# Row-by-row aggregation products with a full-bank moving operand, and the per-row accumulate, finish and store path that follows them

A Trainium2 kernel in raw Bass, reviewed for correctness before it was run.

## The reference

~~~python
import numpy as np
import jax
import jax.numpy as jnp
def _softmax(x, axis=-1):
    return jax.nn.softmax(x, axis=axis)
def _gelu(x):
    return jax.nn.gelu(x, approximate=True)
def _silu(x):
    return jax.nn.silu(x)
def _sigmoid(x):
    return jax.nn.sigmoid(x)
def _layernorm(x, axis=-1, eps=1e-05):
    m = jnp.mean(x, axis=axis, keepdims=True)
    v = jnp.var(x, axis=axis, keepdims=True)
    return (x - m) / jnp.sqrt(v + eps)
def _scatter_add(tgt, idx, src, axis=0):
    return tgt.at[idx].add(src)
def _segment_sum(src, seg, n):
    return jax.ops.segment_sum(src, seg, n)
kernel_name = 'mk_adj_preln_d1_adj_r2_12e606'
def setup_inputs(seed: int=0):
    np.random.seed(seed)
    _w = jnp.asarray
    def _rec_inputs():
        import jax
        import jax.numpy as jnp
        _gk = jax.random.key(seed)
        x = -0.0002928 + 1 * jax.random.normal(jax.random.fold_in(_gk, 1), (4096, 256), jnp.float32)
        _w = (1.0 + jnp.arange(4096, dtype=jnp.float32)) ** (-0.5)
        _w = _w / _w.mean()
        _pij = jnp.clip(0.00195312 * _w[:, None] * _w[None, :], 0.0, 1.0)
        _a = jax.random.uniform(jax.random.fold_in(_gk, 2), (4096, 4096)) < _pij
        _af = _a.astype(jnp.float32)
        adj = _af
        return (x, adj)
    x, adj = _rec_inputs()
    def _L0_gnn_setup():
        import jax, jax.numpy as jnp
        import numpy as np
        SIZE_U = 2048
        SIZE_V = 2048
        N = SIZE_U + SIZE_V
        C_IN = 256
        C_OUT = 256
        EDGE_P = 0.005
        LEAKY_SLOPE = 0.01
        def _xavier_uniform(key, shape):
            fan_in, fan_out = shape
            lim = float(np.sqrt(6.0 / (fan_in + fan_out)))
            return jax.random.uniform(key, shape, jnp.float32, minval=-lim, maxval=lim)
        key = jax.random.key(seed)
        k1, k2, k3, k4 = jax.random.split(key, 4)
        x = jax.random.normal(k1, (N, C_IN), jnp.float32)
        adj = (jax.random.uniform(k2, (N, N)) < EDGE_P).astype(jnp.float32)
        weightr = _xavier_uniform(k3, (C_IN, C_OUT))
        weightd = _xavier_uniform(k4, (C_IN, C_OUT))
        bias = jnp.zeros((C_OUT,), jnp.float32)
        return {'x': x, 'adj': adj, 'weightr': weightr, 'weightd': weightd, 'bias': bias}
    _L0_gnn_all = _L0_gnn_setup()
    _L0_gnn_in = {k: v for k, v in _L0_gnn_all.items() if k in ('weightr', 'weightd', 'bias')}
    del _L0_gnn_all
    return {'x': x, 'adj': adj, 'L0_gnn_weightr': _L0_gnn_in['weightr'], 'L0_gnn_weightd': _L0_gnn_in['weightd'], 'L0_gnn_bias': _L0_gnn_in['bias']}
def reference(x, adj, L0_gnn_weightr, L0_gnn_weightd, L0_gnn_bias):
    import jax
    import jax.numpy as jnp
    def _L0_gnn_ref(x, adj, weightr, weightd, bias):
        import jax, jax.numpy as jnp
        import numpy as np
        SIZE_U = 2048
        SIZE_V = 2048
        N = SIZE_U + SIZE_V
        C_IN = 256
        C_OUT = 256
        EDGE_P = 0.005
        LEAKY_SLOPE = 0.01
        def _xavier_uniform(key, shape):
            fan_in, fan_out = shape
            lim = float(np.sqrt(6.0 / (fan_in + fan_out)))
            return jax.random.uniform(key, shape, jnp.float32, minval=-lim, maxval=lim)
        A = adj + jnp.eye(N, dtype=adj.dtype)
        deg = A.sum(axis=1)
        dinv = jnp.where(deg > 0, jax.lax.rsqrt(deg), 0.0)
        A = A * dinv[:, None] * dinv[None, :]
        R = x[:SIZE_U] @ weightr
        D = x[SIZE_U:] @ weightd
        h = jnp.concatenate([R, D], axis=0)
        out = A @ h + bias
        return jax.nn.leaky_relu(out, negative_slope=LEAKY_SLOPE)
    h = jnp.maximum(_layernorm(x, axis=-1), 0.0)
    x = x + _L0_gnn_ref(h, adj, L0_gnn_weightr, L0_gnn_weightd, L0_gnn_bias)
    return x
_drawn_inputs = setup_inputs
def setup_inputs(seed=0):
    import zlib
    import numpy as np
    out = dict(_drawn_inputs(seed))
    spreads = {'L0_gnn_bias': (0.0, 0.1)}
    factors = {}
    for name, (base, spread) in spreads.items():
        noise = np.random.default_rng([zlib.crc32(name.encode()), seed]).standard_normal(out[name].shape)
        drawn = base * np.exp(spread * noise) if base else spread * noise
        out[name] = jnp.asarray(drawn.astype(out[name].dtype))
    for name, factor in factors.items():
        out[name] = (out[name] * factor).astype(out[name].dtype)
    return out
~~~

## The kernel before

This version passed the check below.

~~~python
from contextlib import ExitStack
import concourse.bass as bass
from concourse import mybir
F32 = mybir.dt.float32
F16 = mybir.dt.float16
F8 = mybir.dt.float8e4
U32 = mybir.dt.uint32
I32 = mybir.dt.int32
U8 = mybir.dt.uint8
ALU = mybir.AluOpType
ACT = mybir.ActivationFunctionType
AX_X = mybir.AxisListType.X
RMAX = bass.bass_isa.ReduceOp.max
P = 128
LANES = 4
EPS = 1e-5
SLOPE = 0.01
DEG_FLOOR = 2.0 ** -100
EXP_MASK = 0x7F800000
RING = 6
HALVES = 2
H_RATE = 1
FILL, OVER = 0.8, 1.8
REST_FIRST = 4
G_FIRST = 3
G_LAG = 1
LOAD_US, BLOCK_US = 6.6, 0.216
EARLY, LEAST = 12, 2
STAGES = 4
def h_slot(q):
    return 1 + q // H_RATE
def g_slot(u):
    return max(2 * u + 2, G_FIRST)
def plan_products(tiles):
    quads, pairs = tiles // LANES, tiles // 2
    own = {p: LANES // 2 * (p // (LANES // 2)) for p in range(pairs)}
    todo = {p: list(range(own[p], pairs)) for p in range(pairs)}
    slots, clock = [], 0.0
    for t in range(tiles + 2):
        items = []
        clock = max(clock, LOAD_US * t) + 0.9
        for q in range(quads):
            if t == h_slot(q):
                items += [("X", q, 0), ("X", q, 1)] + [("H", q - 1, 0), ("H", q - 1, 1)] * (q > 0)
                clock += 4.5
        if t == h_slot(quads - 1) + 1:
            items += [("H", quads - 1, 0), ("H", quads - 1, 1)]
            clock += 3.5
        p = (t - 3) // 2
        if t % 2 == 1 and p >= 0 and own[p]:
            items.append(("M", p, list(range(own[p]))))
            clock += 4 * own[p] * BLOCK_US
        while t < tiles:
            ready = [(len([u for u in us if g_slot(u) + G_LAG <= t]), -p) for p, us in todo.items() if 2 * p + 3 <= t]
            n, p = max(ready, default=(0, 0))
            late = clock > LOAD_US * (t + FILL) and (items or clock > LOAD_US * (t + OVER))
            if n < (1 if t < EARLY else LEAST) or late:
                break
            us, todo[-p] = todo[-p][:n], todo[-p][n:]
            items.append(("M", -p, us))
            clock += 4 * n * BLOCK_US
        slots.append(items)
    rest = sorted((p for p in todo if todo[p]), key=lambda p: -len(todo[p]))
    rest = rest[:REST_FIRST] + rest[:REST_FIRST - 1:-1]
    return slots, [("M", p, todo[p]) for p in rest]
def gnn_layer(nc, x, adj, weightr, weightd, bias, out):
    N, C = x.shape
    TILES = N // P
    QUADS = TILES // LANES
    PAIRS = TILES // 2
    WORDS = N // LANES // P
    KC = C // P
    HALF = N // HALVES
    assert C == 2 * P and WORDS == QUADS and N % (LANES * P) == 0
    x_q = x.rearrange("(q w b) c -> q w b c", w=P, b=LANES)
    out_q = out.rearrange("(q w b) c -> q w b c", w=P, b=LANES)
    adj_q = adj.rearrange("(q w b) m -> q w b m", w=P, b=LANES)
    slots, rest = plan_products(TILES)
    ring_items = [it for s in slots for it in s] + rest
    bank_of, evac_count, seen = [], [], {"act": 0, "dve": 0}
    for n, it in enumerate(ring_items):
        who = "dve" if it[0] == "M" else "act"
        seen[who] += 1
        bank_of.append(n % RING)
        evac_count.append((who, seen[who]))
    sums = [n for n, it in enumerate(ring_items) if it[0] == "M"]
    last_sum = {ring_items[n][1]: k for k, n in enumerate(sums)}
    row_item = {}
    for k, n in enumerate(sums):
        row_item.setdefault(ring_items[n][1], k)
    with ExitStack() as ctx:
        def sb(name, shape, dt):
            return ctx.enter_context(nc.sbuf_tensor(name, shape, dt))
        def sem(name):
            return ctx.enter_context(nc.semaphore(name))
        stage = sb("stage", [P, STAGES, HALF], F32)
        adj8 = sb("adj8", [P, 2, N], F8)
        upper_words = sum(LANES * (QUADS - q) for q in range(QUADS))
        upper = sb("upper", [P, upper_words, P], U32)
        lower = sb("lower", [P, 2, 2, QUADS - 1, P], U32)
        acc = sb("acc", [P, TILES, C], F32)
        gq = sb("gq", [P, QUADS, LANES * C], F32)
        centre = sb("centre", [P, LANES, C], F32)
        hT = sb("hT", [P, 2, 2, KC, P], F32)
        w_sb = sb("w_sb", [P, 2, KC, C], F32)
        ident = sb("ident", [P, P], F32)
        bias_sb = sb("bias_sb", [P, C], F32)
        differs = sb("differs", [P, HALF], U8)
        stats = sb("stats", [P, LANES, 6], F32)
        meanvar = sb("meanvar", [P, TILES, 2], F32)
        rowsum = sb("rowsum", [P, TILES, HALVES], F32)
        bad = sb("bad", [P, TILES * HALVES], F32)
        deg = sb("deg", [P, TILES], F32)
        mask = sb("mask", [P, TILES], F32)
        zin = sb("zin", [P, 2, 2], F32)
        zrec = sb("zrec", [P, 2, 2], F32)
        zroot = sb("zroot", [P, 2, 2], F32)
        znew = sb("znew", [P, 2, 2], F32)
        dinv_out = sb("dinv_out", [P, TILES], F32)
        c_in = sb("c_in", [P, TILES], F32)
        scale = sb("scale", [P, 6], F32)
        verdict = sb("verdict", [P, 4], F32)
        general_flag = sb("general_flag", [P, 1], I32)
        def first_word(t):
            q = t // LANES
            return sum(LANES * (QUADS - k) for k in range(q)) + (t % LANES) * (QUADS - q)
        def words(t, J0, J1):
            q = t // LANES
            if J1 <= q:
                return lower[:, (t // 2) % 2, t % 2, J0:J1, :]
            return upper[:, first_word(t) + J0 - q:first_word(t) + J1 - q, :]
        def weights8(t, J, b):
            w = words(t, J, J + 1).rearrange("p o m -> p (o m)")
            return w.bitcast(F8).rearrange("p (m b) -> p m b", b=LANES)[:, :, b]
        def part16(u, part):
            at = (u % 2) * 2 * C
            return gq[:, u // 2, at:at + 2 * C].bitcast(F16)[:, part * 2 * C:(part + 1) * 2 * C]
        tr = ctx.enter_context(nc.psum_tensor("tr", [P, 2, 4, P], F32))
        ring = ctx.enter_context(nc.psum_tensor("ring", [P, RING, 2 * C], F32))
        w_in = sem("w_in")
        bias_in = sem("bias_in")
        x_in = [sem(f"x_in{q}") for q in range(QUADS)]
        adj_in = [sem(f"adj_in{k}") for k in range(STAGES)]
        xres_in = [sem(f"xres_in{q}") for q in range(QUADS)]
        ident_ready = sem("ident_ready")
        pool_step = sem("pool_step")
        wmax_ready = sem("wmax_ready")
        wmax_all = sem("wmax_all")
        scale_ready = sem("scale_ready")
        cast_done = sem("cast_done")
        check_done = sem("check_done")
        adj_turned = sem("adj_turned")
        words_ready = sem("words_ready")
        mean_ready = sem("mean_ready")
        centred = sem("centred")
        h_turned = sem("h_turned")
        h_made = sem("h_made")
        act_evac = sem("act_evac")
        sums_made = sem("sums_made")
        sums_added = sem("sums_added")
        zrec_ready = sem("zrec_ready")
        root_warm = sem("root_warm")
        root_ready = sem("root_ready")
        acc_ready = sem("acc_ready")
        high_ready = sem("high_ready")
        g_ready = sem("g_ready")
        verdict_ready = sem("verdict_ready")
        verdict_all = sem("verdict_all")
        flag_ready = sem("flag_ready")
        out_ready = sem("out_ready")
        out_done = sem("out_done")
        dve_step = sem("dve_step")
        gen_x_in = sem("gen_x_in")
        gen_relu_ready = sem("gen_relu_ready")
        gen_h_turned = sem("gen_h_turned")
        gen_hT_ready = sem("gen_hT_ready")
        gen_h_made = sem("gen_h_made")
        gen_g_ready = sem("gen_g_ready")
        gen_adj_in = sem("gen_adj_in")
        gen_turned = sem("gen_turned")
        gen_adjT_ready = sem("gen_adjT_ready")
        gen_sum_made = sem("gen_sum_made")
        gen_y_ready = sem("gen_y_ready")
        gen_stored = sem("gen_stored")
        gen_step = sem("gen_step")
        spare = upper[:].rearrange("p n m -> p (n m)").bitcast(F32)
        gen_g = spare[:, 0:TILES * C].rearrange("p (t c) -> p t c", c=C)
        gen_x, gen_relu, gen_y, gen_hT = [spare[:, (TILES + k) * C:(TILES + k + 1) * C] for k in range(4)]
        gen_adj = stage[:].rearrange("p s m -> p (s m)")[:, 0:N]
        gen_adjT = hT[:].rearrange("p e a k m -> p (e a k m)").rearrange("p (s m) -> p s m", s=2)
        def x_again(q):
            flat = stage[:].rearrange("p s m -> p (s m)")
            return flat[:, q * LANES * C:(q + 1) * LANES * C].rearrange("p (b c) -> p b c", b=LANES)
        finish_order = sorted(last_sum, key=lambda p: last_sum[p])
        def hw_count(q):
            return max(evac_count[n][1] for n, it in enumerate(ring_items) if it[0] == "H" and it[1] == q)
        def pair(p):
            return acc[:, 2 * p:2 * p + 2, :].rearrange("p b c -> p (b c)")
        def adj_is_general(eng):
            return eng.value_load(general_flag[0:1, 0:1], min_val=0, max_val=1) > 0
        def rows_of(dram, q, b):
            return dram[bass.ds(q, 1), :, b, :].rearrange("o w m -> (o w) m")
        block = ctx.enter_context(nc.Block())
        @block.sync
        def _(sp):
            for n in range(TILES * HALVES):
                t, h = n // HALVES, n % HALVES
                if n >= STAGES:
                    sp.wait_ge(cast_done, n - STAGES + 1)
                    sp.wait_ge(check_done, n - STAGES + 1)
                sp.dma_start(stage[:, n % STAGES, :],
                             adj_q[t // LANES, :, t % LANES, h * HALF:(h + 1) * HALF]).then_inc(adj_in[n % STAGES], 16)
                for q in range(QUADS):
                    if n == max(0, HALVES * (h_slot(q) - 2) + 1):
                        sp.dma_start(acc[:, LANES * q:LANES * (q + 1), :], x_q[q]).then_inc(x_in[q], 16)
                if n == 1:
                    sp.dma_start(w_sb[:, 0], weightr.rearrange("(k p) c -> p k c", p=P)).then_inc(w_in, 16)
                    sp.dma_start(w_sb[:, 1], weightd.rearrange("(k p) c -> p k c", p=P)).then_inc(w_in, 16)
            sp.dma_start(bias_sb[:], bias.rearrange("(o c) -> o c", o=1).broadcast_to([P, C])).then_inc(bias_in, 16)
            sp.wait_ge(cast_done, TILES * HALVES)
            sp.wait_ge(check_done, TILES * HALVES)
            for q in range(QUADS):
                sp.dma_start(x_again(q), x_q[q]).then_inc(xres_in[q], 16)
            for n, p in enumerate(finish_order):
                sp.wait_ge(out_ready, n + 1)
                q, r = p // 2, p % 2
                sp.dma_start(out_q[q, :, 2 * r:2 * r + 2, :], acc[:, 2 * p:2 * p + 2, :]).then_inc(out_done, 16)
            sp.wait_ge(out_done, 16 * PAIRS)
        @block.gpsimd
        def _(pool):
            nc.gpsimd.memset(ident[:], 0.0).then_inc(pool_step, 1)
            pool.wait_ge(pool_step, 1)
            nc.gpsimd.affine_select(out=ident[:], in_=ident[:], compare_op=ALU.not_equal, fill=1.0, base=0,
                                    pattern=[[-1, P]], channel_multiplier=1).then_inc(ident_ready, 1)
            pool_steps = [1]
            def step(ins):
                pool_steps[0] += 1
                ins.then_inc(pool_step, 1)
                pool.wait_ge(pool_step, pool_steps[0])
            def centre_rows(q):
                pool.wait_ge(mean_ready, q + 1)
                if q:
                    pool.wait_ge(h_turned, 2 * q)
                for b in range(LANES):
                    i = LANES * q + b
                    ins = nc.gpsimd.tensor_scalar(centre[:, b, :], acc[:, i, :], -1.0, meanvar[:, i, 0:1],
                                                  ALU.mult, ALU.add)
                ins.then_inc(centred, 1)
            def roots(u):
                i0, i1 = 2 * u, 2 * u + 2
                pool.wait_ge(root_ready, u + 1)
                if u == 0:
                    pool.wait_ge(scale_ready, 1)
                step(nc.gpsimd.tensor_tensor(znew[:], zroot[:], zroot[:], ALU.mult))
                step(nc.gpsimd.tensor_tensor(znew[:], znew[:], zin[:], ALU.mult))
                step(nc.gpsimd.tensor_scalar(znew[:], znew[:], -0.5, 1.5, ALU.mult, ALU.add))
                step(nc.gpsimd.tensor_tensor(znew[:], znew[:], zroot[:], ALU.mult))
                nc.gpsimd.tensor_tensor(dinv_out[:, i0:i1], znew[:, 0, :], mask[:, i0:i1], ALU.mult)
                step(nc.gpsimd.tensor_tensor(c_in[:, i0:i1], znew[:, 1, :], mask[:, i0:i1], ALU.mult))
                nc.gpsimd.tensor_scalar(dinv_out[:, i0:i1], dinv_out[:, i0:i1], scale[:, 4:5], 0.0, ALU.mult, ALU.add)
                step(nc.gpsimd.tensor_scalar(c_in[:, i0:i1], c_in[:, i0:i1], scale[:, 3:4], 0.0, ALU.mult, ALU.add))
            def scaled_rows(u):
                if u % 2 == 0:
                    pool.wait_ge(act_evac, hw_count(u // 2))
                    pool.wait_ge(centred, u // 2 + 1)
                for i in (2 * u, 2 * u + 1):
                    b = i % LANES
                    ins = nc.gpsimd.tensor_scalar(acc[:, i, :], gq[:, u // 2, b * C:(b + 1) * C], c_in[:, i:i + 1],
                                                  0.0, ALU.mult, ALU.add)
                ins.then_inc(acc_ready, 1)
            def low_part(u):
                pool.wait_ge(high_ready, u + 1)
                pool.wait_ge(acc_ready, u + 1)
                nc.gpsimd.tensor_tensor(part16(u, 1), pair(u), part16(u, 0), ALU.subtract).then_inc(g_ready, 1)
            for t in range(TILES + 1):
                if t == 0:
                    centre_rows(0)
                    pool.wait_ge(wmax_ready, 1)
                    nc.gpsimd.partition_all_reduce(scale[:, 1:2], scale[:, 0:1], P, RMAX).then_inc(wmax_all, 1)
                mine = [u for u in range(PAIRS) if g_slot(u) == t]
                for u in mine:
                    roots(u)
                    scaled_rows(u)
                    if u == mine[-1]:
                        for k in range(1, QUADS):
                            if t == h_slot(k) - 1:
                                centre_rows(k)
                    low_part(u)
                if not mine:
                    for k in range(1, QUADS):
                        if t == h_slot(k) - 1:
                            centre_rows(k)
            pool.wait_ge(verdict_ready, 1)
            nc.gpsimd.partition_all_reduce(verdict[:, 3:4], verdict[:, 2:3], P, RMAX).then_inc(verdict_all, 1)
        @block.scalar
        def _(act):
            ring_at = [0]
            def cast(t, h):
                n = HALVES * t + h
                act.wait_ge(adj_in[n % STAGES], 16 * (n // STAGES + 1))
                if t >= 2:
                    act.wait_ge(adj_turned, 2 * (t - 1))
                    act.wait_ge(check_done, HALVES * (t - 2) + h + 1)
                nc.scalar.activation(adj8[:, t % 2, h * HALF:(h + 1) * HALF], stage[:, n % STAGES, :], ACT.Copy,
                                     accum_out=rowsum[:, t, h:h + 1], saturate=False).then_inc(cast_done, 1)
            def take_words(t, bank):
                act.wait_ge(adj_turned, 2 * t + bank + 1)
                J0, J1, q = 4 * bank, 4 * bank + 4, t // LANES
                if bank == 0 and t % 2 == 0 and t // 2 - 2 >= 2:
                    act.wait_ge(sums_made, row_item[t // 2 - 2] + 1)
                cuts = sorted({J0, min(max(q, J0), J1), J1})
                ins = None
                for a, b in zip(cuts, cuts[1:]):
                    ins = nc.scalar.copy(words(t, a, b), tr[:, bank, a - J0:b - J0, :].bitcast(U32))
                ins.then_inc(words_ready, 1)
            def evacuate(item):
                kind, q, e = item
                n = ring_at[0]
                bank = ring[:, n % RING, :]
                if kind == "X":
                    act.wait_ge(h_turned, 2 * q + e + 1)
                    if q >= 1:
                        act.wait_ge(h_made, 2 * (q - 1) + e + 1)
                    nc.scalar.activation(hT[:, e].rearrange("p a k m -> p (a k m)"), bank, ACT.Relu,
                                         scale=-1.0).then_inc(act_evac, 1)
                else:
                    act.wait_ge(h_made, 2 * q + e + 1)
                    nc.scalar.copy(gq[:, q, e * 2 * C:(e + 1) * 2 * C], bank).then_inc(act_evac, 1)
            def slot(t, items):
                if t < TILES:
                    cast(t, 0)
                if 1 <= t <= TILES:
                    take_words(t - 1, 0)
                if t < TILES:
                    cast(t, 1)
                for u in range(PAIRS):
                    if t == g_slot(u):
                        act.wait_ge(zrec_ready, u + 1)
                        if u:
                            act.wait_ge(acc_ready, u)
                        nc.scalar.activation(zroot[:], zrec[:], ACT.Sqrt).then_inc(root_ready, 1)
                if 1 <= t <= TILES:
                    take_words(t - 1, 1)
                for it in items:
                    if it[0] != "M":
                        evacuate(it)
                    ring_at[0] += 1
            act.wait_ge(ident_ready, 1)
            nc.scalar.activation(zroot[:, 0, 0:1], ident[:, 0:1], ACT.Sqrt).then_inc(root_warm, 1)
            act.wait_ge(root_warm, 1)
            for t in range(TILES + 1):
                slot(t, slots[t - 1] if t >= 1 else [])
            act.wait_ge(flag_ready, 1)
            with act.If(adj_is_general(act)):
                act.wait_ge(out_done, 16 * PAIRS)
                for w in range(2):
                    with act.Fori(w * QUADS // 2, (w + 1) * QUADS // 2) as q:
                        for b in range(LANES):
                            act.dma_start(gen_x, rows_of(x_q, q, b)).then_inc(gen_x_in, 16)
                            act.wait_ge(gen_relu_ready, q * LANES + (b + 1))
                with act.Fori(0, QUADS) as q:
                    for b in range(LANES):
                        act.dma_start(gen_adj, rows_of(adj_q, q, b)).then_inc(gen_adj_in, 16)
                        act.dma_start(gen_x, rows_of(x_q, q, b)).then_inc(gen_adj_in, 16)
                        act.wait_ge(gen_y_ready, q * LANES + (b + 1))
                        act.dma_start(rows_of(out_q, q, b), gen_y).then_inc(gen_stored, 16)
                        act.wait_ge(gen_stored, q * (16 * LANES) + 16 * (b + 1))
        @block.vector
        def _(dve):
            steps = [0]
            def step(ins):
                steps[0] += 1
                ins.then_inc(dve_step, 1)
                dve.wait_ge(dve_step, steps[0])
            def check(t, h):
                n = HALVES * t + h
                dve.wait_ge(cast_done, n + 1)
                if n:
                    dve.wait_ge(check_done, n)
                nc.vector.scalar_tensor_tensor(out=differs[:], in0=stage[:, n % STAGES, :], scalar=0.0,
                                               in1=adj8[:, t % 2, h * HALF:(h + 1) * HALF], op0=ALU.add,
                                               op1=ALU.not_equal, accum_out=bad[:, n:n + 1]).then_inc(check_done, 1)
            def norm(q):
                dve.wait_ge(x_in[q], 16)
                if q:
                    dve.wait_ge(mean_ready, q)
                for b in range(LANES):
                    ins = nc.vector.bn_stats(stats[:, b, :], acc[:, LANES * q + b, :])
                step(ins)
                for b in range(LANES):
                    ins = nc.vector.bn_aggr(meanvar[:, LANES * q + b, :], stats[:, b, :])
                ins.then_inc(mean_ready, 1)
            def degrees(u):
                i0, i1 = 2 * u, 2 * u + 2
                dve.wait_ge(cast_done, HALVES * i1)
                step(nc.vector.scalar_tensor_tensor(out=deg[:, i0:i1], in0=rowsum[:, i0:i1, 0], scalar=1.0,
                                                    in1=rowsum[:, i0:i1, 1], op0=ALU.add, op1=ALU.add))
                nc.vector.tensor_scalar(mask[:, i0:i1], deg[:, i0:i1], 0.0, None, ALU.is_gt)
                step(nc.vector.tensor_scalar(zin[:, 0, :], deg[:, i0:i1], DEG_FLOOR, None, ALU.max))
                dve.wait_ge(mean_ready, u // 2 + 1)
                step(nc.vector.scalar_tensor_tensor(out=zin[:, 1, :], in0=meanvar[:, i0:i1, 1], scalar=EPS,
                                                    in1=zin[:, 0, :], op0=ALU.add, op1=ALU.mult))
                nc.vector.reciprocal(zrec[:], zin[:]).then_inc(zrec_ready, 1)
            def high_part(u):
                dve.wait_ge(acc_ready, u + 1)
                nc.vector.tensor_copy(part16(u, 0), pair(u)).then_inc(high_ready, 1)
            sums_at = [0]
            def add_sums():
                k = sums_at[0]
                sums_at[0] += 1
                n = sums[k]
                p = ring_items[n][1]
                dve.wait_ge(sums_made, k + 1)
                dve.wait_ge(g_ready, p + 1)
                if k:
                    dve.wait_ge(sums_added, k)
                nc.vector.tensor_tensor(pair(p), pair(p), ring[:, bank_of[n], :], ALU.add).then_inc(sums_added, 1)
                if last_sum[p] == k:
                    finish(p, k)
            def finish(p, k):
                if p == finish_order[0]:
                    dve.wait_ge(bias_in, 16)
                dve.wait_ge(sums_added, k + 1)
                for i in (2 * p, 2 * p + 1):
                    ins = nc.vector.scalar_tensor_tensor(out=acc[:, i, :], in0=acc[:, i, :],
                                                         scalar=dinv_out[:, i:i + 1], in1=bias_sb[:],
                                                         op0=ALU.mult, op1=ALU.add)
                step(ins)
                step(nc.vector.scalar_tensor_tensor(out=pair(p), in0=pair(p), scalar=SLOPE, in1=pair(p),
                                                    op0=ALU.mult, op1=ALU.max))
                dve.wait_ge(xres_in[p // 2], 16)
                again = x_again(p // 2)[:, 2 * (p % 2):2 * (p % 2) + 2, :].rearrange("p b c -> p (b c)")
                nc.vector.tensor_tensor(pair(p), pair(p), again, ALU.add).then_inc(out_ready, 1)
            check(0, 0)
            norm(0)
            dve.wait_ge(w_in, 32)
            nc.vector.tensor_reduce(scale[:, 0:1], w_sb[:].rearrange("p a k c -> p (a k c)"), AX_X, ALU.max,
                                    apply_absolute_value=True).then_inc(wmax_ready, 1)
            check(0, 1)
            dve.wait_ge(wmax_all, 1)
            step(nc.vector.tensor_scalar(scale[:, 2:3].bitcast(U32), scale[:, 1:2].bitcast(U32), EXP_MASK, None,
                                         ALU.bitwise_and))
            step(nc.vector.tensor_scalar(scale[:, 2:3], scale[:, 2:3], 2.0 ** -60, 2.0 ** 60, ALU.max, ALU.min))
            step(nc.vector.reciprocal(scale[:, 3:4], scale[:, 2:3]))
            step(nc.vector.tensor_scalar(scale[:, 3:4], scale[:, 3:4], 64.0, None, ALU.mult))
            nc.vector.tensor_scalar(scale[:, 4:5], scale[:, 2:3], 1.0 / 64.0, None, ALU.mult).then_inc(scale_ready, 1)
            due, at = {}, 0
            for t, items in enumerate(slots):
                for it in items:
                    if it[0] == "M":
                        at = max(at, t + 1, 2 * it[1] + 3)
                        due.setdefault(at, []).append(it)
            for t in range(TILES + 2):
                makes = [u for u in range(PAIRS) if g_slot(u) == t]
                if makes:
                    degrees(makes[0])
                if 0 < t < TILES:
                    check(t, 0)
                mine = due.get(t, [])
                for _ in mine[:len(mine) // 2]:
                    add_sums()
                for k in range(1, QUADS):
                    if t == h_slot(k) - 1:
                        norm(k)
                if 0 < t < TILES:
                    check(t, 1)
                for u in makes:
                    if u != makes[0]:
                        degrees(u)
                    high_part(u)
                for _ in mine[len(mine) // 2:]:
                    add_sums()
                if t == TILES:
                    dve.wait_ge(check_done, TILES * HALVES)
                    nc.vector.tensor_reduce(verdict[:, 0:1], bad[:], AX_X, ALU.max)
                    step(nc.vector.tensor_reduce(verdict[:, 1:2], deg[:], AX_X, ALU.min))
                    step(nc.vector.tensor_scalar(verdict[:, 1:2], verdict[:, 1:2], 1.0, None, ALU.is_lt))
                    nc.vector.tensor_tensor(verdict[:, 2:3], verdict[:, 0:1], verdict[:, 1:2],
                                            ALU.max).then_inc(verdict_ready, 1)
            while sums_at[0] < len(sums):
                add_sums()
                if sums_at[0] == len(sums) - 2:
                    dve.wait_ge(verdict_all, 1)
                    nc.vector.tensor_scalar(general_flag[:], verdict[:, 3:4], 0.0, None, ALU.is_gt).then_inc(flag_ready, 1)
            dve.wait_ge(flag_ready, 1)
            with dve.If(adj_is_general(dve)):
                nc.vector.tensor_scalar(c_in[:], c_in[:], scale[:, 4:5], None, ALU.mult).then_inc(gen_step, 1)
                nc.vector.tensor_scalar(dinv_out[:], dinv_out[:], scale[:, 3:4], None, ALU.mult).then_inc(gen_step, 1)
                dve.wait_ge(gen_step, 2)
                for w in range(2):
                    with dve.Fori(w * QUADS // 2, (w + 1) * QUADS // 2) as q:
                        for b in range(LANES):
                            i = q * LANES + b
                            dve.wait_ge(gen_x_in, q * (16 * LANES) + 16 * (b + 1))
                            nc.vector.tensor_scalar(gen_relu, gen_x, meanvar[:, bass.ds(i, 1), 0], 0.0,
                                                    ALU.subtract, ALU.max).then_inc(gen_relu_ready, 1)
                            dve.wait_ge(gen_h_turned, i + 1)
                            nc.vector.tensor_copy(gen_hT, ring[:, 0, 0:C]).then_inc(gen_hT_ready, 1)
                            dve.wait_ge(gen_h_made, i + 1)
                            nc.vector.tensor_scalar(gen_g[:, bass.ds(i, 1), :].rearrange("p o c -> p (o c)"),
                                                    ring[:, 1, 0:C], c_in[:, bass.ds(i, 1)], None,
                                                    ALU.mult).then_inc(gen_g_ready, 1)
                with dve.Fori(0, QUADS) as q:
                    for b in range(LANES):
                        i = q * LANES + b
                        for k in range(TILES // 4):
                            dve.wait_ge(gen_turned, i * (TILES // 4) + (k + 1))
                            nc.vector.tensor_copy(gen_adjT[:, k % 2, :], ring[:, k % 2, :]).then_inc(gen_adjT_ready, 1)
                        dve.wait_ge(gen_sum_made, i + 1)
                        dve.wait_ge(gen_adj_in, q * (32 * LANES) + 32 * (b + 1))
                        nc.vector.tensor_tensor(gen_y, gen_g[:, bass.ds(i, 1), :].rearrange("p o c -> p (o c)"),
                                                ring[:, 2, 0:C], ALU.add).then_inc(gen_step, 1)
                        dve.wait_ge(gen_step, i * 3 + 3)
                        nc.vector.scalar_tensor_tensor(out=gen_y, in0=gen_y, scalar=dinv_out[:, bass.ds(i, 1)],
                                                       in1=bias_sb[:], op0=ALU.mult, op1=ALU.add).then_inc(gen_step, 1)
                        dve.wait_ge(gen_step, i * 3 + 4)
                        nc.vector.scalar_tensor_tensor(out=gen_y, in0=gen_y, scalar=SLOPE, in1=gen_y,
                                                       op0=ALU.mult, op1=ALU.max).then_inc(gen_step, 1)
                        dve.wait_ge(gen_step, i * 3 + 5)
                        nc.vector.tensor_tensor(gen_y, gen_y, gen_x, ALU.add).then_inc(gen_y_ready, 1)
        @block.tensor
        def _(pe):
            ring_at = [0]
            def turn_adj(t):
                for bank in range(2):
                    if bank == 0:
                        pe.wait_ge(cast_done, HALVES * t + 1)
                    else:
                        pe.wait_ge(cast_done, HALVES * t + 2)
                    if t:
                        pe.wait_ge(words_ready, 2 * (t - 1) + bank + 1)
                    for k in range(4):
                        J = 4 * bank + k
                        ins = pe.transpose(tr[:, bank, k, :],
                                           adj8[:, t % 2, J * LANES * P:(J + 1) * LANES * P].bitcast(F32), ident[:])
                    ins.then_inc(adj_turned, 1)
            def item(it):
                n = ring_at[0]
                ring_at[0] += 1
                bank = ring[:, bank_of[n], :]
                if n >= RING:
                    who, count = evac_count[n - RING]
                    pe.wait_ge(act_evac if who == "act" else sums_added, count)
                if it[0] == "X":
                    _, q, e = it
                    pe.wait_ge(centred, q + 1)
                    for a in range(2):
                        for k in range(KC):
                            at = (a * KC + k) * P
                            ins = pe.transpose(bank[:, at:at + P], centre[:, 2 * e + a, k * P:(k + 1) * P], ident[:])
                    ins.then_inc(h_turned, 1)
                elif it[0] == "H":
                    _, q, e = it
                    if q == 0:
                        pe.wait_ge(w_in, 32)
                    pe.wait_ge(act_evac, evac_count[ring_items.index(("X", q, e))][1])
                    w = 0 if q < QUADS // 2 else 1
                    for a in range(2):
                        for k in range(KC):
                            ins = pe.matmul(bank[:, a * C:(a + 1) * C], hT[:, e, a, k, :], w_sb[:, w, k, :],
                                            start=(k == 0), stop=(k == KC - 1))
                    ins.then_inc(h_made, 1)
                else:
                    _, p, us = it
                    pe.wait_ge(words_ready, 2 * (2 * p + 1) + 2)
                    pe.wait_ge(g_ready, us[-1] + 1)
                    for a in range(2):
                        for u in us:
                            for b in range(2):
                                for part in range(2):
                                    ins = pe.matmul(bank[:, a * C:(a + 1) * C],
                                                    weights8(2 * p + a, u // 2, 2 * (u % 2) + b),
                                                    part16(u, part)[:, b * C:(b + 1) * C],
                                                    start=(u == us[0] and b == 0 and part == 0),
                                                    stop=(u == us[-1] and b == 1 and part == 1))
                    ins.then_inc(sums_made, 1)
            pe.wait_ge(ident_ready, 1)
            for t, items in enumerate(slots):
                if t < TILES:
                    turn_adj(t)
                for it in items:
                    item(it)
            for it in rest:
                item(it)
            pe.wait_ge(flag_ready, 1)
            with pe.If(adj_is_general(pe)):
                pe.wait_ge(sums_added, len(sums))
                for w in range(2):
                    with pe.Fori(w * QUADS // 2, (w + 1) * QUADS // 2) as q:
                        for b in range(LANES):
                            i = q * LANES + b
                            pe.wait_ge(gen_relu_ready, i + 1)
                            for k in range(KC):
                                ins = pe.transpose(ring[:, 0, k * P:(k + 1) * P], gen_relu[:, k * P:(k + 1) * P],
                                                   ident[:])
                            ins.then_inc(gen_h_turned, 1)
                            pe.wait_ge(gen_hT_ready, i + 1)
                            for k in range(KC):
                                ins = pe.matmul(ring[:, 1, 0:C], gen_hT[:, k * P:(k + 1) * P], w_sb[:, w, k, :],
                                                start=(k == 0), stop=(k == KC - 1))
                            ins.then_inc(gen_h_made, 1)
                pe.wait_ge(gen_g_ready, TILES)
                with pe.Fori(0, QUADS) as q:
                    for b in range(LANES):
                        i = q * LANES + b
                        pe.wait_ge(gen_adj_in, q * (32 * LANES) + 32 * (b + 1))
                        for k in range(TILES // 4 + 1):
                            if k < TILES // 4:
                                if k >= 2:
                                    pe.wait_ge(gen_adjT_ready, i * (TILES // 4) + (k - 1))
                                cols = gen_adj[:, k * 4 * P:(k + 1) * 4 * P].rearrange("p (w j) -> p j w", j=4)
                                for j in range(4):
                                    ins = pe.transpose(ring[:, k % 2, j * P:(j + 1) * P], cols[:, j, :], ident[:])
                                ins.then_inc(gen_turned, 1)
                            if k >= 1:
                                pe.wait_ge(gen_adjT_ready, i * (TILES // 4) + k)
                                for j in range(4):
                                    ins = pe.matmul(ring[:, 2, 0:C], gen_adjT[:, (k - 1) % 2, j * P:(j + 1) * P],
                                                    gen_g[:, 4 * (k - 1) + j, :], start=(k == 1 and j == 0),
                                                    stop=(k == TILES // 4 and j == 3))
                        ins.then_inc(gen_sum_made, 1)
_INS = ["x", "adj", "L0_gnn_weightr", "L0_gnn_weightd", "L0_gnn_bias"]
_OUT = ((4096, 256), "float32")
def kernel(**inputs):
    import numpy as _np
    import concourse.bacc as _bacc
    from concourse import mybir as _mybir
    from concourse.bass_utils import run_bass_kernel_spmd as _run
    nc = _bacc.Bacc("TRN2", target_bir_lowering=False, num_devices=1)
    arrays, args = {}, []
    for name in _INS:
        a = _np.ascontiguousarray(inputs[name])
        arrays[f"in_{name}_dram"] = a
        args.append(nc.dram_tensor(f"in_{name}_dram", a.shape, _mybir.dt.from_np(a.dtype), kind="ExternalInput").ap())
    dt = _mybir.dt.from_np(_np.dtype(_OUT[1]))
    args.append(nc.dram_tensor("out_0_dram", _OUT[0], dt, kind="ExternalOutput").ap())
    gnn_layer(nc, *args)
    r = _run(nc, [arrays], core_ids=[0])
    return r.results[0]["out_0_dram"]
~~~

## The change

For products over five or more column pairs, the change treats the two row tiles of a pair as separate ring items. Each adjacency weight block then multiplies the high and low fp16 halves of g in one 512-column matmul, so weights are loaded once instead of twice. VectorE adds the two half-banks into the accumulator row. The last product is always split, so rows are finished and stored individually and the tail after the final matmul is shorter.

~~~diff
--- before.py
+++ after.py
@@ -18,18 +18,23 @@
 DEG_FLOOR = 2.0 ** -100
 EXP_MASK = 0x7F800000
 RING = 6
 HALVES = 2
-H_RATE = 1
 FILL, OVER = 0.8, 1.8
 REST_FIRST = 4
 G_FIRST = 3
 G_LAG = 1
 LOAD_US, BLOCK_US = 6.6, 0.216
 EARLY, LEAST = 12, 2
 STAGES = 4
+WIDE = 5
+BOTH = (0, 1)
+def one_by_one(item, wide=WIDE):
+    if item[0] != "M" or len(item[2]) < wide:
+        return [item]
+    return [item[:3] + ((a,),) for a in BOTH]
 def h_slot(q):
-    return 1 + q // H_RATE
+    return 1 + q
 def g_slot(u):
     return max(2 * u + 2, G_FIRST)
 def plan_products(tiles):
     quads, pairs = tiles // LANES, tiles // 2
@@ -47,23 +52,24 @@
             items += [("H", quads - 1, 0), ("H", quads - 1, 1)]
             clock += 3.5
         p = (t - 3) // 2
         if t % 2 == 1 and p >= 0 and own[p]:
-            items.append(("M", p, list(range(own[p]))))
+            items.append(("M", p, list(range(own[p])), BOTH))
             clock += 4 * own[p] * BLOCK_US
         while t < tiles:
             ready = [(len([u for u in us if g_slot(u) + G_LAG <= t]), -p) for p, us in todo.items() if 2 * p + 3 <= t]
             n, p = max(ready, default=(0, 0))
             late = clock > LOAD_US * (t + FILL) and (items or clock > LOAD_US * (t + OVER))
             if n < (1 if t < EARLY else LEAST) or late:
                 break
             us, todo[-p] = todo[-p][:n], todo[-p][n:]
-            items.append(("M", -p, us))
+            items.append(("M", -p, us, BOTH))
             clock += 4 * n * BLOCK_US
-        slots.append(items)
+        slots.append([row for it in items for row in one_by_one(it)])
     rest = sorted((p for p in todo if todo[p]), key=lambda p: -len(todo[p]))
-    rest = rest[:REST_FIRST] + rest[:REST_FIRST - 1:-1]
-    return slots, [("M", p, todo[p]) for p in rest]
+    rest = [("M", p, todo[p], BOTH) for p in rest[:REST_FIRST] + rest[:REST_FIRST - 1:-1]]
+    rest = [row for it in rest[:-1] for row in one_by_one(it)] + one_by_one(rest[-1], 0)
+    return slots, rest
 def gnn_layer(nc, x, adj, weightr, weightd, bias, out):
     N, C = x.shape
     TILES = N // P
     QUADS = TILES // LANES
@@ -83,12 +89,16 @@
         seen[who] += 1
         bank_of.append(n % RING)
         evac_count.append((who, seen[who]))
     sums = [n for n, it in enumerate(ring_items) if it[0] == "M"]
-    last_sum = {ring_items[n][1]: k for k, n in enumerate(sums)}
+    last_sum = {(ring_items[n][1], a): k for k, n in enumerate(sums) for a in ring_items[n][3]}
+    finishes = [(k, ring_items[n][1], [a for a in BOTH if last_sum[ring_items[n][1], a] == k])
+                for k, n in enumerate(sums)]
+    finishes = [f for f in finishes if f[2]]
     row_item = {}
     for k, n in enumerate(sums):
-        row_item.setdefault(ring_items[n][1], k)
+        if ring_items[n][2][0] == 0:
+            row_item[ring_items[n][1]] = k
     with ExitStack() as ctx:
         def sb(name, shape, dt):
             return ctx.enter_context(nc.sbuf_tensor(name, shape, dt))
         def sem(name):
@@ -117,9 +127,9 @@
         zroot = sb("zroot", [P, 2, 2], F32)
         znew = sb("znew", [P, 2, 2], F32)
         dinv_out = sb("dinv_out", [P, TILES], F32)
         c_in = sb("c_in", [P, TILES], F32)
-        scale = sb("scale", [P, 6], F32)
+        scale = sb("scale", [P, 5], F32)
         verdict = sb("verdict", [P, 4], F32)
         general_flag = sb("general_flag", [P, 1], I32)
         def first_word(t):
             q = t // LANES
@@ -134,8 +144,12 @@
             return w.bitcast(F8).rearrange("p (m b) -> p m b", b=LANES)[:, :, b]
         def part16(u, part):
             at = (u % 2) * 2 * C
             return gq[:, u // 2, at:at + 2 * C].bitcast(F16)[:, part * 2 * C:(part + 1) * 2 * C]
+        def parts16(u, b):
+            at = (u % 2) * 2 * C
+            return gq[:, u // 2, at:at + 2 * C].bitcast(F16).rearrange("p (part b c) -> p part b c", part=2,
+                                                                       b=2)[:, :, b, :]
         tr = ctx.enter_context(nc.psum_tensor("tr", [P, 2, 4, P], F32))
         ring = ctx.enter_context(nc.psum_tensor("ring", [P, RING, 2 * C], F32))
         w_in = sem("w_in")
         bias_in = sem("bias_in")
@@ -190,13 +204,14 @@
         gen_adjT = hT[:].rearrange("p e a k m -> p (e a k m)").rearrange("p (s m) -> p s m", s=2)
         def x_again(q):
             flat = stage[:].rearrange("p s m -> p (s m)")
             return flat[:, q * LANES * C:(q + 1) * LANES * C].rearrange("p (b c) -> p b c", b=LANES)
-        finish_order = sorted(last_sum, key=lambda p: last_sum[p])
         def hw_count(q):
             return max(evac_count[n][1] for n, it in enumerate(ring_items) if it[0] == "H" and it[1] == q)
         def pair(p):
             return acc[:, 2 * p:2 * p + 2, :].rearrange("p b c -> p (b c)")
+        def rows_of_pair(p, rows):
+            return acc[:, 2 * p + rows[0]:2 * p + rows[-1] + 1, :].rearrange("p b c -> p (b c)")
         def adj_is_general(eng):
             return eng.value_load(general_flag[0:1, 0:1], min_val=0, max_val=1) > 0
         def rows_of(dram, q, b):
             return dram[bass.ds(q, 1), :, b, :].rearrange("o w m -> (o w) m")
@@ -220,13 +235,14 @@
             sp.wait_ge(cast_done, TILES * HALVES)
             sp.wait_ge(check_done, TILES * HALVES)
             for q in range(QUADS):
                 sp.dma_start(x_again(q), x_q[q]).then_inc(xres_in[q], 16)
-            for n, p in enumerate(finish_order):
+            for n, (_, p, rows) in enumerate(finishes):
                 sp.wait_ge(out_ready, n + 1)
-                q, r = p // 2, p % 2
-                sp.dma_start(out_q[q, :, 2 * r:2 * r + 2, :], acc[:, 2 * p:2 * p + 2, :]).then_inc(out_done, 16)
-            sp.wait_ge(out_done, 16 * PAIRS)
+                i0, i1 = 2 * p + rows[0], 2 * p + rows[-1] + 1
+                b0 = i0 % LANES
+                sp.dma_start(out_q[p // 2, :, b0:b0 + i1 - i0, :], acc[:, i0:i1, :]).then_inc(out_done, 16)
+            sp.wait_ge(out_done, 16 * len(finishes))
         @block.gpsimd
         def _(pool):
             nc.gpsimd.memset(ident[:], 0.0).then_inc(pool_step, 1)
             pool.wait_ge(pool_step, 1)
@@ -351,9 +367,9 @@
             for t in range(TILES + 1):
                 slot(t, slots[t - 1] if t >= 1 else [])
             act.wait_ge(flag_ready, 1)
             with act.If(adj_is_general(act)):
-                act.wait_ge(out_done, 16 * PAIRS)
+                act.wait_ge(out_done, 16 * len(finishes))
                 for w in range(2):
                     with act.Fori(w * QUADS // 2, (w + 1) * QUADS // 2) as q:
                         for b in range(LANES):
                             act.dma_start(gen_x, rows_of(x_q, q, b)).then_inc(gen_x_in, 16)
@@ -408,30 +424,38 @@
             def add_sums():
                 k = sums_at[0]
                 sums_at[0] += 1
                 n = sums[k]
-                p = ring_items[n][1]
+                _, p, _, rows = ring_items[n]
+                bank = ring[:, bank_of[n], :]
                 dve.wait_ge(sums_made, k + 1)
                 dve.wait_ge(g_ready, p + 1)
                 if k:
                     dve.wait_ge(sums_added, k)
-                nc.vector.tensor_tensor(pair(p), pair(p), ring[:, bank_of[n], :], ALU.add).then_inc(sums_added, 1)
-                if last_sum[p] == k:
-                    finish(p, k)
-            def finish(p, k):
-                if p == finish_order[0]:
+                at = rows_of_pair(p, rows)
+                if len(rows) == 1:
+                    step(nc.vector.tensor_tensor(at, at, bank[:, 0:C], ALU.add))
+                    nc.vector.tensor_tensor(at, at, bank[:, C:2 * C], ALU.add).then_inc(sums_added, 1)
+                else:
+                    nc.vector.tensor_tensor(at, at, bank, ALU.add).then_inc(sums_added, 1)
+                for complete in finishes:
+                    if complete[0] == k:
+                        finish(*complete)
+            def finish(k, p, rows):
+                if k == finishes[0][0]:
                     dve.wait_ge(bias_in, 16)
                 dve.wait_ge(sums_added, k + 1)
-                for i in (2 * p, 2 * p + 1):
+                for i in range(2 * p + rows[0], 2 * p + rows[-1] + 1):
                     ins = nc.vector.scalar_tensor_tensor(out=acc[:, i, :], in0=acc[:, i, :],
                                                          scalar=dinv_out[:, i:i + 1], in1=bias_sb[:],
                                                          op0=ALU.mult, op1=ALU.add)
                 step(ins)
-                step(nc.vector.scalar_tensor_tensor(out=pair(p), in0=pair(p), scalar=SLOPE, in1=pair(p),
-                                                    op0=ALU.mult, op1=ALU.max))
+                at = rows_of_pair(p, rows)
+                step(nc.vector.scalar_tensor_tensor(out=at, in0=at, scalar=SLOPE, in1=at, op0=ALU.mult, op1=ALU.max))
                 dve.wait_ge(xres_in[p // 2], 16)
-                again = x_again(p // 2)[:, 2 * (p % 2):2 * (p % 2) + 2, :].rearrange("p b c -> p (b c)")
-                nc.vector.tensor_tensor(pair(p), pair(p), again, ALU.add).then_inc(out_ready, 1)
+                b0 = 2 * (p % 2) + rows[0]
+                again = x_again(p // 2)[:, b0:b0 + len(rows), :].rearrange("p b c -> p (b c)")
+                nc.vector.tensor_tensor(at, at, again, ALU.add).then_inc(out_ready, 1)
             check(0, 0)
             norm(0)
             dve.wait_ge(w_in, 32)
             nc.vector.tensor_reduce(scale[:, 0:1], w_sb[:].rearrange("p a k c -> p (a k c)"), AX_X, ALU.max,
@@ -560,20 +584,25 @@
                             ins = pe.matmul(bank[:, a * C:(a + 1) * C], hT[:, e, a, k, :], w_sb[:, w, k, :],
                                             start=(k == 0), stop=(k == KC - 1))
                     ins.then_inc(h_made, 1)
                 else:
-                    _, p, us = it
+                    _, p, us, rows = it
                     pe.wait_ge(words_ready, 2 * (2 * p + 1) + 2)
                     pe.wait_ge(g_ready, us[-1] + 1)
-                    for a in range(2):
-                        for u in us:
-                            for b in range(2):
+                    columns = [(u, b) for u in us for b in range(2)]
+                    if len(rows) == 1:
+                        for u, b in columns:
+                            ins = pe.matmul(bank, weights8(2 * p + rows[0], u // 2, 2 * (u % 2) + b), parts16(u, b),
+                                            start=((u, b) == columns[0]), stop=((u, b) == columns[-1]))
+                    else:
+                        for a in rows:
+                            for u, b in columns:
                                 for part in range(2):
                                     ins = pe.matmul(bank[:, a * C:(a + 1) * C],
                                                     weights8(2 * p + a, u // 2, 2 * (u % 2) + b),
                                                     part16(u, part)[:, b * C:(b + 1) * C],
-                                                    start=(u == us[0] and b == 0 and part == 0),
-                                                    stop=(u == us[-1] and b == 1 and part == 1))
+                                                    start=((u, b) == columns[0] and part == 0),
+                                                    stop=((u, b) == columns[-1] and part == 1))
                     ins.then_inc(sums_made, 1)
             pe.wait_ge(ident_ready, 1)
             for t, items in enumerate(slots):
                 if t < TILES:
~~~

## The check

The check is the build for the chip, then a run in the instruction-level simulator with its race detector on. The run must end, and the outputs must be finite and agree with the reference within bounds. The ways it can end:

A. it passes
B. a data race: two accesses to the same memory (SBUF, PSUM or DRAM) that nothing orders, a PSUM bank conflict among them
C. a semaphore race: a wait that different increments can meet, or an increment or clear that is not ordered with a wait and can change what the wait sees
D. deadlock or hang: instructions wait on each other for ever, whether the build finds the cycle, the simulator stops, or the run times out
E. NaN or inf turns up in an output or on the way
F. wrong values: finite, but they differ from the reference by more than the check allows
G. a read of memory that was never written or still holds another tile's data, or an access out of bounds
H. the build refuses the kernel: no space, an operand or instruction that the hardware rules do not allow, or a check of the builder such as low-precision accumulation
I. the chip stops the program with an error

## The review, before the run

**Operand layout (least trusted place).** The new call is `pe.matmul(bank, weights8(...), parts16(u, b), ...)`. `bank` is [128, 512] and `parts16` is [128, 2, 256].
- The element counts agree: 2·256 = 512 fp32, exactly one 2 KiB bank. The Trainium skill's TensorE page gives 512 moving columns as the limit.
- The rearrange `(part b c)` over 1024 fp16 values puts part at stride 512 and b at stride 256. That matches `part16(u, part)[:, b*C:(b+1)*C]`.
- The output is 2-D and the moving operand 3-D. A builder that insists on equal shapes rather than equal free sizes would refuse it. Nothing shown says it does.

**PSUM accumulation.** A one-row item owns its bank. `start` is set only on `columns[0]`, whose 512 columns cover the whole bank, and every later matmul writes the same columns. Two-row items keep the former order: group a=0 finishes before a=1 starts.

**Ring reuse.** `bank_of` and `evac_count` are built from the list after splitting, and ACT's `ring_at` walks the same slots. A one-row item does two DVE adds but increments `sums_added` once, on the second. The first goes through `step`, which waits for completion. Both reads of the bank are therefore done before `pe.wait_ge(... sums_added, count)` lets PE overwrite it. The second add's read of `at` is ordered by the same `step`.

**`lower` double buffer.** ACT's `take_words` waits for `row_item[t // 2 - 2] + 1`. Own products of p = 6..15 have 6 to 14 entries and are now split.
- The new `row_item` assignment keeps the last item with `us[0] == 0`, which is row 1, so both rows have been read before the overwrite.
- For p ≥ 2 only the own item starts at 0, because `todo[p]` starts at `own[p]` ≥ 2.

**Deadlock.** If a slot held more than six items, PE in slot t could wait for DVE iteration t+1.
- That iteration needs ACT slot t+1: casts, `take_words(t, ·)` and the roots.
- Those need `turn_adj(t)`, which precedes slot t's items, and the own product in `slots[t-1]`, which is earlier in PE order.
- X and H items stand first in a slot. ACT evacuates them without waiting for DVE's sums of that slot.
- `high_part` waits only for `acc_ready`, which Pool makes before any `centre_rows` of the same iteration that might wait on PE.
- Every wait points to an earlier item, so there is no cycle.

**Finish too early?** `finish` waits for `xres_in`, which needs all checks done. u = 15 has `g_slot` 32, plus lag 33, so it never fits `t < tiles`. Every pair keeps u = 15 for `rest`, so each `last_sum[p, a]` falls in the final while loop, after all checks.

**Counts.** `finishes` has one entry per completing k, with rows [0, 1], [0] or [1].
- `out_ready` gets one increment per entry, and SP waits `n + 1` in the same order.
- Both `out_done` waits became `16 * len(finishes)`, at most 512.
- The bias wait uses `finishes[0][0]`.
- The flag is written at `len(sums) - 2`, which the loop reaches because `rest` has at least 17 items.

**Indices.** The output uses `b0 = i0 % LANES` with `acc[:, i0:i1]`. The residual uses `2*(p%2) + rows[0]`. For p = 3, row 1 this gives tile 7, quad 1, b = 3 in both. While row 0 is being stored, DVE writes only row 1, which is different bytes.

**Tuple shapes.** X and H remain 3-tuples; M items are 4-tuples everywhere they are unpacked. `one_by_one` tests `item[0] != "M"` before `len`. `ring_items.index(("X", q, e))` still matches.

**Other.** `scale` shrinks to 5 columns and only columns 0..4 are used. `H_RATE` has no remaining use. SBUF and PSUM sizes do not grow.

**Numerics.** High and low products accumulate in separate fp32 columns and are added one after the other. This is at least as accurate as mixing them in one accumulator. The inputs are 0/1, so the fp8 weights are exact and the general branch stays untaken.

Chances: A 88%, B 2%, C 1%, D 3%, E 0.5%, F 2%, G 0.5%, H 2.5%, I 0.5%.
Forecast: A

## The result

The version passed the check.

## Which parts matter

Each of these was run through the same check:

- the change without its part at lines 429 to 575 (from `step(nc.vector.scalar_tensor_tensor(out=pair(p), in0=pair(p), scalar=S`) of the kernel before: was refused by the build ("ValueError: too many values to unpack (expected 3) /   line 660, in kernel: gnn_layer(nc, *args) /   line 544, in gnn_layer: @block.tensor")

## Why

The pass shows that this build and run raised no error, race or wrong value. The reasons below are read from the code except where a run is named, and every slip named is not run unless stated otherwise.

**Item format.** One run decides this point. With the part at lines 429 to 575 left out, the build stopped with "ValueError: too many values to unpack (expected 3)" in the tensor block. The planner already emitted four-field M items, while PE still had `_, p, us = it`. The full change has `_, p, us, rows = it`. That run never reached the simulator, so it says nothing about ordering or values.

**Full-bank product.** `parts16(u, b)` is [128, 2, 256], or 512 columns, and `bank` is 512 fp32. The build accepted a 3-D moving operand against a 2-D output. `start` is set only on `columns[0]`, which covers every column that later matmuls add to. In the two-row form, row 0's group is complete before row 1's `start`. Had rows become the inner loop, that `start` would have cleared row 0's written bits and its next matmul would have overwritten the partial sum. The Trainium skill's PSUM page describes this clearing over a whole bank. It also says a VectorE instruction can take only one tensor from PSUM, so both half-banks cannot be folded in a single add of the two. The code adds them in two instructions instead.

**Two adds, one increment.** `step(nc.vector.tensor_tensor(at, at, bank[:, 0:C], ALU.add))` waits for the first add before the second reads `at`. Only the second carries `.then_inc(sums_added, 1)`. `evac_count` also counts one per item, so PE's `pe.wait_ge(act_evac if who == "act" else sums_added, count)` passes after both reads of the bank. Incrementing on both adds would let PE write a bank that VectorE had not finished reading. Leaving out the `step` would leave the read of `at` with no wait behind its write.

**`lower` reuse.** Pairs p and p+2 share a buffer. `row_item` now keeps the last item whose first column is 0, which is row 1 for a split own product. ACT's wait therefore covers both rows. Keeping `setdefault` would have covered only row 0, but would not clearly have broken the kernel. The own product of p stands in slot 2p+3, and `take_words(2p+4, 0)` also waits on `adj_turned` from `turn_adj(2p+4)`, which PE issues after it.

**Waiting in a circle.** In PE code order, `turn_adj(t)` precedes slot t's items. VectorE sums the M items among them in iteration t+1 at the earliest. If PE stalls inside slot t for a ring bank, the casts and word copies that VectorE's iteration t+1 needs ask nothing of PE beyond `turn_adj(t)` and earlier work, which PE has already issued.

**Finish and store.** `g_slot(15)` is 32, and with `G_LAG` it needs t of at least 33, while the planner adds from `todo` only for `t < tiles`. Every pair therefore keeps column pair 15 for `rest`, and no `finish` runs before the checks that `xres_in` depends on. `finishes` is one list in `k` order, used by VectorE and SP alike, and both `out_done` waits use `16 * len(finishes)`. The last product always splits, so there are at least 17 stores. The old `16 * PAIRS` = 256 could have been met with a store still in flight.

**Not settled.** No output shows how many items were split or whether any slot exceeded six. By the code, a 0/1 adjacency does not take the general branch, so its changed wait was not exercised. No timing is shown.

## On a chip

The pass covers one simulated run and leaves open the timing gain and whether the chip's engine overlap agrees with the simulator's. The Trainium skill's PSUM page says that a kernel in which one group's start clears another's written bits gives wrong numbers with no error, so a chip run should still be compared with the reference. Nothing shown measures this version on a chip.

## The review in hindsight

The forecast of A was right. The deciding step was the ring count: "A one-row item does two DVE adds but increments `sums_added` once, on the second." That tied the new pair of reads to the unchanged `evac_count` and closed one possible race. The `g_slot` 32 plus lag 33 argument did the same for a `finish` that might wait on checks VectorE had not yet made.

It placed least trust in the operand shapes of the 512-column matmul and kept 2.5% for a refusal. The build accepted them.

The deadlock paragraph is the loosest. "Every wait points to an earlier item, so there is no cycle" is a general claim resting on a few cases, and no slot was counted out to show how many items it holds. The sentence on accuracy, "at least as accurate", is likewise asserted; the passing bounds show only that the result is close enough.

On `lower`, the review credits `row_item` alone. PE order, through `adj_turned`, supplies a second guard that it did not mention.

## What to carry to other kernels

When a work item gains a field, follow it to every place that unpacks it: the run that left out the part holding PE's new unpacking failed at the build on exactly that. When one item becomes two, or one evacuation becomes two instructions, recount every semaphore by item, put the release on the last read, and check that every earlier read is finished by then. Replace fixed totals such as a store count with the length of the list that both the producer and the waiter walk.
